# A change to a kernel

A Trainium2 kernel in Tile. Each change is traced through the code before it is run; then its result is given, and at the end why.

## The inputs

The reference program's inputs, by name, type and shape:

~~~text
x: float32 [16, 128, 512]
ctx_1024: float32 [16, 2048, 512]
L0_xattn_wq: float32 [512, 512]
L0_xattn_bq: float32 [512]
L0_xattn_wk: float32 [512, 512]
L0_xattn_bk: float32 [512]
L0_xattn_wv: float32 [512, 512]
L0_xattn_bv: float32 [512]
L0_xattn_wo: float32 [512, 512]
L0_xattn_bo: float32 [512]
L0_attn_in_proj_w: float32 [2048, 512]
L0_attn_conv_w: float32 [1024, 4]
L0_attn_conv_b: float32 [1024]
L0_attn_x_proj_w: float32 [64, 1024]
L0_attn_dt_proj_w: float32 [1024, 32]
L0_attn_dt_proj_b: float32 [1024]
L0_attn_A_log: float32 [1024, 16]
L0_attn_D: float32 [1024]
L0_attn_out_proj_w: float32 [512, 1024]
L0_attn_mlp_w1: float32 [2048, 512]
L0_attn_mlp_b1: float32 [2048]
L0_attn_mlp_w2: float32 [512, 2048]
L0_attn_mlp_b2: float32 [512]
L0_attn_norm1_w: float32 [512]
L0_ffn_cond: float32 [4, 2048, 256]
L0_ffn_mask: float32 [4, 2048]
L0_ffn_W_shared: float32 [512, 512]
L0_ffn_W_expert: float32 [512, 512]
L0_ffn_W_gate: float32 [512, 7]
L0_ffn_bias: float32 [512]
~~~

## The kernel

This version passes the check below. Parts that the changes do not touch are left out, as marked.

~~~python
from contextlib import ExitStack
import concourse.bass as bass
import concourse.tile as tile
from concourse import mybir
from concourse._compat import with_exitstack
from concourse.masks import make_identity
FP = mybir.dt.float32
AF = mybir.ActivationFunctionType
ALU = mybir.AluOpType
AX = mybir.AxisListType
PSUM = bass.MemoryType.PSUM
DRAM = bass.MemoryType.DRAM
P = 128
B, NQ, D, S = 16, 128, 512, 2048
H, HD = 16, 32
KC = D // P
SB = S // 512
DI, DS, DTR = 1024, 16, 32
EC = DI // P
DFF = 2048
FC = DFF // P
GB = 2
GT = GB * NQ
MB = 2
MT = MB * NQ
NE = 7
NH = 4
@with_exitstack
def perceiver_layer(ctx: ExitStack, tc: tile.TileContext, a: dict, out: bass.AP):
    nc = tc.nc
    const = ctx.enter_context(tc.tile_pool(name="const", bufs=1))
    dram = ctx.enter_context(tc.tile_pool(name="dram", bufs=1, space=DRAM))
    ident = const.tile([P, P], FP, tag="ident", name="ident")
    make_identity(nc, ident)
    def const_in(name, shape):
        t = const.tile(shape, FP, tag=name, name=name)
        nc.gpsimd.dma_start(t, a[name])
        return t
    def row_in(pool, name):
        t = pool.tile([P, D], FP, tag=name, name=name)
        nc.gpsimd.dma_start(t, a[name].partition_broadcast(P))
        return t
    x1d = dram.tile([B, NQ, D], FP, tag="x1d", name="x1d")
    zd = dram.tile([B, NQ, D], FP, tag="zd", name="zd")
    bcd = dram.tile([B // GB, 2 * DS, GT], FP, tag="bcd", name="bcd")
    mv = const.tile([P, B, 2], FP, tag="mv", name="mv")
    rstd = const.tile([P, B], FP, tag="rstd", name="rstd")
    mvz = const.tile([P, B, 2], FP, tag="mvz", name="mvz")
    def moments(pool, dst, src):
        st = pool.tile([P, 6], FP, tag="st", name="st", bufs=4)
        nc.vector.bn_stats(st, src)
        nc.vector.bn_aggr(dst, st)
    def mean_square(pool, dst, m):
        n = m.shape[1]
        nc.vector.tensor_tensor(dst, m[:, :, 0], m[:, :, 0], ALU.mult)
        nc.vector.tensor_tensor(dst, dst, m[:, :, 1], ALU.add)
    def inv_sqrt(pool, dst, src, eps):
        n = src.shape[1]
        v, y, t = (pool.tile([P, MB], FP, tag=k, name=k)[:, 0:n] for k in ("rv", "ry", "rt"))
        nc.vector.tensor_scalar_add(v, src, eps)
        nc.scalar.activation(y, v, AF.Ln)
        nc.scalar.activation(y, y, AF.Exp, scale=-0.5)
        nc.vector.tensor_tensor(t, y, y, ALU.mult)
        nc.vector.tensor_tensor(t, t, v, ALU.mult)
        nc.vector.tensor_scalar(t, t, -0.5, 1.5, ALU.mult, ALU.add)
        nc.vector.tensor_tensor(dst, y, t, ALU.mult)
    NG = B // GB
    NU = B * SB * 4
    LAG = 22
    NF = B // MB
    with ExitStack() as es:
        acon = es.enter_context(tc.tile_pool(name="acon", bufs=1))
        keep = es.enter_context(tc.tile_pool(name="keep", bufs=2))
        ssm = es.enter_context(tc.tile_pool(name="ssm", bufs=2))
        psum = es.enter_context(tc.tile_pool(name="psum", bufs=1, space=PSUM))
        att = es.enter_context(ExitStack())
        pool = att.enter_context(tc.tile_pool(name="att", bufs=2))
        es.enter_context(tc.manual_schedule())
        def acon_in(name, shape, src=None):
            t = acon.tile(shape, FP, tag=name, name=name)
            nc.gpsimd.dma_start(t, a[name] if src is None else src)
            return t
        banks = [psum.tile([P, 512], FP, tag=f"s{j}", name=f"bank{j}") for j in range(4)]
        avp = psum.tile([P, 4, P], FP, tag="av", name="avp")
        hst = [psum.tile([P, NH // 2, GT], FP, tag=f"h{i}", name=f"hst{i}") for i in range(2)]
        kvp = psum.tile([P, 512], FP, tag="kv", name="kvp")
        wk = pool.tile([P, KC, 512], FP, tag="wk", name="wk", bufs=1)
        wv = pool.tile([P, KC, 512], FP, tag="wv", name="wv", bufs=1)
# ... lines 89 to 91 left out
        bo = row_in(acon, "bo")
        scale = float(HD) ** -0.5
        nc.vector.tensor_scalar_mul(bq, bq, scale)
        ctx_t, kts, vts, qts, prs, pts, avs, stats, xts, wq_t, wo_t = ({} for _ in range(11))
        def heads(ps):
            return ps.rearrange("p (k q) -> p k q", q=P)
        def load_ctx(g):
            t = pool.tile([P, KC, 512], FP, tag="ctx", name=f"ctx{g}")
            nc.sync.dma_start(t, a["ctxT"][g // SB, g % SB])
            ctx_t[g] = t
        def load_w(i, b):
            t = keep.tile([P, KC, 512], FP, tag="wqo", name=f"wqo{i}_{b}", bufs=1)
            nc.sync.dma_start(t, a["wqkvo"][i])
            return t
        def load_x(b):
            t = keep.tile([P, D], FP, tag="x", name=f"x{b}", bufs=6)
            nc.sync.dma_start(t, a["x"][b])
            xts[b] = t
        def split(u):
            return u // 16, u // 4 % 4, u % 4
        def k_mm(u):
            hg = u % 4
            for kc in range(KC):
                nc.tensor.matmul(
                    kvp,
                    wk[:, kc, hg * P : (hg + 1) * P],
                    ctx_t[u // 4][:, kc, :],
                    start=(kc == 0),
                    stop=(kc == KC - 1),
                )
        def k_out(u):
            hg = u % 4
            t = pool.tile([P, 512], FP, tag="kt", name=f"kt{u}")
            nc.vector.tensor_scalar(t, kvp, bk[:, hg : hg + 1], None, ALU.add)
            kts[u] = t
        def v_mm(u):
            hg = u % 4
            for c in range(4):
                for kc in range(KC):
                    nc.tensor.matmul(
                        kvp[:, c * P : (c + 1) * P],
                        ctx_t[u // 4][:, kc, c * P : (c + 1) * P],
                        wv[:, kc, hg * P : (hg + 1) * P],
                        start=(kc == 0),
                        stop=(kc == KC - 1),
                    )
        def v_out(u):
            t = pool.tile([P, 512], FP, tag="v", name=f"v{u}", bufs=3)
            nc.scalar.copy(t, kvp)
            vts[u] = t
        def scores(u):
            b, sb, hg = split(u)
            for j in range(4):
                rows = slice(j * HD, (j + 1) * HD)
                nc.tensor.matmul(
                    banks[j], qts[b][rows, hg, :], kts[u][rows, :], start=True, stop=True
                )
            del kts[u]
        def maxima(u):
            b, sb, hg = split(u)
            for j in range(4):
                nc.vector.tensor_reduce(
                    stats[b][0][j][:, sb, hg : hg + 1], banks[j], AX.X, ALU.max, negate=True
                )
        def exps(u):
            b, sb, hg = split(u)
            nm, sm = stats[b]
            pr = pool.tile([P, 4, 512], FP, tag="pr", name=f"pr{u}", bufs=1)
# ... lines 160 to 169 left out
        def turn(u, i):
            ps = heads(banks[i])
            for j in range(4):
                nc.tensor.transpose(ps[:, j, :], prs[u][:, j, i * P : (i + 1) * P], ident)
            pT = pool.tile([P, 4, P], FP, tag="pT", name="pT", bufs=4)
            if i % 2 == 0:
                nc.vector.tensor_copy(pT, ps)
            else:
                nc.scalar.copy(pT, ps)
            pts[u, i] = pT
        def weighted(u):
# ... lines 181 to 193 left out
            if hg == 3:
                t = keep.tile([P, 4, P], FP, tag="avs", name=f"avs{b}_{sb}", bufs=5)
                nc.scalar.copy(t, avp)
                avs[b, sb] = t
        def normal(b):
# ... lines 199 to 201 left out
            xn = pool.tile([P, D], FP, tag="xn", name="xn", bufs=1)
# ... lines 203 to 207 left out
            nm = [keep.tile([P, SB, 4], FP, tag=f"nm{j}", name=f"nm{b}_{j}") for j in range(4)]
            sm = keep.tile([P, SB, H], FP, tag="sm", name=f"sm{b}")
            stats[b] = nm, sm
        def turned(b, ps):
            xn = xts.pop((b, "n"))
            for kc in range(KC):
                nc.tensor.transpose(heads(ps)[:, kc, :], xn[:, kc * P : (kc + 1) * P], ident)
            xnT = pool.tile([P, KC, P], FP, tag="xnT", name="xnT", bufs=1)
            nc.vector.tensor_copy(xnT, heads(ps))
            xts[b, "t"] = xnT
        def queries(b, ps):
# ... lines 219 to 229 left out
            qT = pool.tile([P, KC, P], FP, tag="qT", name=f"qT{b}")
# ... lines 231 to 239 left out
        def joined(b):
            parts, sm = stats[b]
            nm = keep.tile([P, SB, H], FP, tag="nm", name=f"nm{b}")
# ... lines 243 to 247 left out
            lo = keep.tile([P, 1, H], FP, tag="lo", name="lo")
# ... lines 249 to 257 left out
        def spread_out(b, sb):
            fx = keep.tile([P, H, HD], FP, tag="fx", name="fx")
            nc.gpsimd.tensor_copy(fx, stats[b][:, sb, :].unsqueeze(2).to_broadcast([P, H, HD]))
            fxs[b, sb] = fx.rearrange("p h d -> p (h d)")
        def scaled(b, sb, ps):
            fx = fxs.pop((b, sb))
            for hg in range(4):
                nc.tensor.transpose(heads(ps)[:, hg, :], fx[:, hg * P : (hg + 1) * P], ident)
            t = avs.pop((b, sb))
            if sb == 0:
                aT = keep.tile([P, KC, P], FP, tag="aT", name="aT", bufs=1)
                avs[b] = aT
                nc.vector.tensor_tensor(aT, t, heads(ps), ALU.mult)
            else:
                nc.vector.tensor_tensor(t, t, heads(ps), ALU.mult)
                nc.gpsimd.tensor_tensor(avs[b], avs[b], t, ALU.add)
        def attended(b, ps):
            aT, wo, x = avs.pop(b), wo_t.pop(b), xts[b]
            for kc in range(KC):
                nc.tensor.matmul(
                    ps, aT[:, kc, :], wo[:, kc, :], start=(kc == 0), stop=(kc == KC - 1)
                )
            nc.vector.tensor_tensor(x, x, ps, ALU.add)
            nc.sync.dma_start(x1d[b], x)
            moments(keep, mv[:, b, :], x)
            inv_sqrt(keep, rstd[:, b : b + 1], mv[:, b, 1:2], 1e-5)
# ... lines 284 to 291 left out
        def bt(t):
            return t.rearrange("p (b t) -> p b t", b=GB)
        def load_win(g, i):
            t = ssm.tile([P, KC, P], FP, tag="ws", name=f"win{g}_{i}", bufs=4)
            nc.sync.dma_start(t, a["win"][i // 4][:, :, (i % 4) * P : (i % 4 + 1) * P])
            wts_in[g, i] = t
        def load_wout(g, i, ec):
            t = ssm.tile([P, KC, P], FP, tag="ws", name=f"wout{g}_{i}_{ec}", bufs=4)
            nc.sync.dma_start(t.rearrange("p a b -> p (a b)"), a["wout"][:, ec, :])
            wts_in[g, i, ec] = t.rearrange("p a b -> p (a b)")
        def normed(b):
            x = xts[b]
            nc.vector.tensor_scalar(
                x, x, mv[:, b, 0:1], rstd[:, b : b + 1], ALU.subtract, ALU.mult
            )
        def z_turned(b, ps):
            g, i = divmod(b, GB)
            if i == 0:
                zTs[g] = ssm.tile([P, KC, GT], FP, tag="zT", name=f"zT{g}", bufs=1)
            for kc in range(KC):
                nc.tensor.transpose(heads(ps)[:, kc, :], xts[b][:, kc * P : (kc + 1) * P], ident)
            nc.scalar.copy(zTs[g][:, :, i * NQ : (i + 1) * NQ], heads(ps))
        def in_proj(g, i, ps):
            w = wts_in.pop((g, i))
            for kc in range(KC):
                nc.tensor.matmul(
                    ps, w[:, kc, :], zTs[g][:, kc, :], start=(kc == 0), stop=(kc == KC - 1)
                )
        def x_part(g, ec, ps):
            ps = ps[:, 0:GT]
            in_proj(g, ec, ps)
            t = ssm.tile([P, GT], FP, tag="xa", name=f"xa{g}_{ec}", bufs=10)
# ... lines 324 to 326 left out
            for k in (2, 1, 0):
                s = 3 - k
                nc.vector.scalar_tensor_tensor(
                    bt(t)[:, :, s:],
                    bt(ps)[:, :, 0 : NQ - s],
                    convw[:, ec, k : k + 1],
                    bt(t)[:, :, s:],
                    ALU.mult,
                    ALU.add,
                )
            xas[g, ec] = t
        def z_part(g, ec, ps):
            ps = ps[:, 0:GT]
            in_proj(g, EC + ec, ps)
            t = ssm.tile([P, GT], FP, tag="zs", name=f"zs{g}_{ec}", bufs=16)
            nc.scalar.copy(t, ps)
            zss[g, ec] = t
        def silus(g, ts):
            for ec in range(EC):
                nc.scalar.activation(ts[g, ec], ts[g, ec], AF.Silu)
            nc.scalar.preload_act_table_set("natural_log_exp_and_others")
        def x_proj(g, ps):
            ps = ps[0 : DTR + 2 * DS, 0:GT]
            for ec in range(EC):
                nc.tensor.matmul(
                    ps, xproj[:, ec, :], xas[g, ec], start=(ec == 0), stop=(ec == EC - 1)
                )
            xd = ssm.tile([DTR + 2 * DS, GT], FP, tag="xd", name=f"xd{g}")
            nc.vector.tensor_copy(xd, ps)
            nc.sync.dma_start(bcd[g], xd[DTR:, :])
            xds[g] = xd
        def load_bc(g, q):
            for base in (0, DS):
                t = ssm.tile([P, NH, GT], FP, tag="bc", name=f"bc{g}_{q}_{base}", bufs=8)
                rows = bcd[g, base + q * NH : base + (q + 1) * NH, :]
                nc.sync.dma_start(
                    t.rearrange("p n t -> p (n t)"),
                    rows.rearrange("n t -> (n t)").partition_broadcast(P),
                )
                bcs[g, q, base > 0] = t
        def dt_first(g, ec, ps):
            ps = ps[:, 0:GT]
            nc.tensor.matmul(
                ps, dtproj[:, ec * P : (ec + 1) * P], xds[g][0:DTR, :], start=True, stop=True
            )
            e = ssm.tile([P, GT], FP, tag="e", name="e", bufs=1)
            nc.scalar.activation(e, ps, AF.Abs, bias=dtb[:, ec : ec + 1])
            nc.scalar.activation(e, e, AF.Exp, scale=-1.0)
            dt = ssm.tile([P, GT], FP, tag="dt", name="dt")
            nc.vector.tensor_scalar(dt, ps, dtb[:, ec : ec + 1], 0.0, ALU.add, ALU.max)
            u = ssm.tile([P, GT], FP, tag="u", name="u", bufs=1)
            nc.gpsimd.tensor_scalar(u, e, 1.0, 1.0, ALU.mult, ALU.add)
            dts[g, ec] = dt, e, u
        def dt_second(g, ec):
            dt, e, u = dts[g, ec]
            nc.vector.scalar_tensor_tensor(e, u, 1.0, e, ALU.subtract, ALU.subtract)
            nc.scalar.activation(u, u, AF.Ln)
            nc.gpsimd.tensor_tensor(dt, dt, e, ALU.subtract)
            nc.gpsimd.tensor_tensor(dt, dt, u, ALU.add)
            dx = ssm.tile([P, GT], FP, tag="dx", name="dx")
            nc.gpsimd.tensor_tensor(dx, dt, xas[g, ec], ALU.mult)
            dts[g, ec] = dt, dx
        def inputs(g, r):
# ... lines 390 to 392 left out
            for i in range(2):
                w = ssm.tile([P, NH // 2, GT], FP, tag="w", name=f"w{i}", bufs=6)
# ... lines 395 to 401 left out
        def anew(i):
            nc.vector.memset(hst[i].rearrange("p n (b t) -> p (n b) t", b=GB)[:, :, 0:1], 0.0)
        def decays(g, r, i):
# ... lines 405 to 414 left out
            if q == 0 and i == 1:
                y = ssm.tile([P, GT], FP, tag="y", name="y")
                nc.scalar.activation(y, xas[g, ec], AF.Copy, scale=dskip[:, ec : ec + 1])
                ys[g, ec] = y
        def scan(g, r, i):
# ... lines 420 to 431 left out
            elif (q, i) == (0, 1):
                s = ssm.tile([P, 2, GT], FP, tag="ysum", name="ysum", bufs=1)
# ... lines 434 to 438 left out
            if (q, i) == (3, 1):
# ... lines 440 to 442 left out
                nc.gpsimd.tensor_tensor(y, y, s[:, 1, :], ALU.add)
                nc.gpsimd.tensor_tensor(zss[g, ec], y, zss[g, ec], ALU.mult)
                del ysum[g, ec], xas[g, ec], dts[g, ec]
        def projected(g, i, ps):
            b = g * GB + i
            x = xts.pop(b)
            for ec in range(EC):
                nc.tensor.matmul(
                    ps,
                    zss[g, ec][:, i * NQ : (i + 1) * NQ],
                    wts_in.pop((g, i, ec)),
                    start=(ec == 0),
                    stop=(ec == EC - 1),
                )
                if ec + 4 < EC:
                    load_wout(g, i, ec + 4)
            nc.vector.tensor_tensor(x, x, ps, ALU.add)
            moments(keep, mvz[:, b, :], x)
            if b // MB == NF - 1:
                xrs[b] = x
            else:
                nc.sync.dma_start(zd[b], x)
            done.add(b)
        fpool, fcs, xrs, hss, mTs, fTs, accs, stage, done = [], {}, {}, {}, {}, {}, {}, {}, set()
        wfs, turn_of = {}, [0]
        def open_ffn():
            p = es.enter_context(tc.tile_pool(name="ffn", bufs=1))
            fpool.append(p)
            def put_in(name, src, shape):
                t = p.tile(shape, FP, tag=name, name=name)
                nc.gpsimd.dma_start(t, src)
                fcs[name] = t
            put_in("normw", a["normw"].partition_broadcast(P), [P, D])
            put_in("b1", a["b1"], [P, FC])
            put_in("b2", a["b2"].partition_broadcast(P), [P, D])
            put_in("wg", a["wg"], [P, KC, NE])
            put_in("fbias", a["fbias"].partition_broadcast(P), [P, D])
            put_in("wsh", a["wsh"], [P, KC, D])
        def load_wex():
            fcs["wex"] = keep.tile([P, KC, D], FP, tag="wqo", name="wex", bufs=1)
            nc.sync.dma_start(fcs["wex"], a["wex"])
        def bank():
            t = (banks[0], banks[1], avp.rearrange("p k q -> p (k q)"), kvp)[turn_of[0] % 4]
            turn_of[0] += 1
            return t
        def seqs(m):
            return [(i, m * MB + i) for i in range(MB)]
        def load_wf(m, k, q):
            for i in range(2):
                t = fpool[0].tile([P, 1024], FP, tag="wf", name=f"wf{m}_{k}_{q}_{i}", bufs=4)
                if k == 1:
                    t = t.rearrange("p (a b) -> p a b", b=256)
                    nc.sync.dma_start(t, a["w1"][q][:, :, i * 256 : (i + 1) * 256])
                else:
                    t = t.rearrange("p (a b) -> p a b", b=512)
                    nc.sync.dma_start(t, a["w2"][:, q * 4 + i * 2 : q * 4 + i * 2 + 2, :])
                wfs[m, k, q, i] = t
        def load_z(m):
            for i, b in seqs(m):
                assert b in done
                xrs[b] = fpool[0].tile([P, D], FP, tag="xr", name=f"xr{b}", bufs=4)
                nc.sync.dma_start(xrs[b], zd[b])
        def load_x1(m):
            for i, b in seqs(m):
                t = keep.tile([P, H, HD], FP, tag="fx", name=f"x1_{b}")
                stage[b, "x1"] = t.rearrange("p h d -> p (h d)")
                nc.sync.dma_start(stage[b, "x1"], x1d[b])
        def small(name, shape):
            return fpool[0].tile(shape, FP, tag=name, name=name, bufs=2)
        def z_norm(m):
            ms, r = small("ms", [P, MB]), small("rz", [P, MB])
            mean_square(keep, ms, mvz[:, m * MB : (m + 1) * MB, :])
            inv_sqrt(keep, r, ms, 1e-6)
            for i, b in seqs(m):
                nc.vector.scalar_tensor_tensor(
                    xrs[b], xrs[b], r[:, i : i + 1], fcs["normw"], ALU.mult, ALU.mult
                )
        def turned_in(src, b, key):
            ps = bank()
            for kc in range(KC):
                nc.tensor.transpose(heads(ps)[:, kc, :], src[:, kc * P : (kc + 1) * P], ident)
            stage[b, key] = ps
        def turned_out(m, key, dst):
            t = fpool[0].tile([P, KC, MT], FP, tag=key, name=f"{key}{m}")
            dst[m] = t
            for i, b in seqs(m):
                copy = nc.vector.tensor_copy if i else nc.scalar.copy
                copy(t[:, :, i * NQ : (i + 1) * NQ], heads(stage.pop((b, key))))
        def hidden(m, q):
            if q == 0:
                turn_of[0] += 2
            ps = [bank(), bank()]
            for j in range(4):
                w = wfs[m, 1, q, j // 2]
                for kc in range(KC):
                    nc.tensor.matmul(
                        ps[j // 2][:, j % 2 * MT : (j % 2 + 1) * MT],
                        w[:, kc, j % 2 * P : (j % 2 + 1) * P],
                        mTs[m][:, kc, :],
                        start=(kc == 0),
                        stop=(kc == KC - 1),
                    )
            stage[m, q] = ps
        def gelus(m, q):
            ps = stage.pop((m, q))
            t = fpool[0].tile([P, 4, MT], FP, tag="hs", name=f"hs{m}_{q}", bufs=4)
            for j in range(4):
                fc = q * 4 + j
                nc.scalar.activation(
                    t[:, j, :],
                    ps[j // 2][:, j % 2 * MT : (j % 2 + 1) * MT],
                    AF.Gelu,
                    bias=fcs["b1"][:, fc : fc + 1],
                )
            nc.scalar.preload_act_table_set("natural_log_exp_and_others")
            hss[m, q] = t
        def second(m, q):
            if q == 0:
                accs[m] = [bank(), bank()]
            for j in range(4):
                for i in range(MB):
                    nc.tensor.matmul(
                        accs[m][i],
                        hss[m, q][:, j, i * NQ : (i + 1) * NQ],
                        wfs[m, 2, q, j // 2][:, j % 2, :],
                        start=(q == 0 and j == 0),
                        stop=(q == 3 and j == 3),
                    )
        def with_b2(m):
            for i, b in seqs(m):
                nc.gpsimd.tensor_tensor(xrs[b], xrs[b], fcs["b2"], ALU.add)
        def mlp_sum(m):
            mv2 = small("mv2", [P, MB, 2])
            for i, b in seqs(m):
                nc.vector.tensor_tensor(xrs[b], xrs[b], accs[m][i], ALU.add)
                moments(keep, mv2[:, i, :], xrs[b])
            r, ms = small("r2", [P, MB]), small("ms", [P, MB])
            mean_square(keep, ms, mv2)
            inv_sqrt(keep, r, ms, 1e-6)
            stage[m, "r2"] = r
        def mlp_norm(m):
            mv3, r, r3 = small("mv3", [P, MB, 2]), stage.pop((m, "r2")), small("r3", [P, MB])
            for i, b in seqs(m):
                nc.vector.scalar_tensor_tensor(
                    xrs[b], xrs[b], r[:, i : i + 1], fcs["normw"], ALU.mult, ALU.mult
                )
                nc.vector.tensor_tensor(xrs[b], xrs[b], stage.pop((b, "x1")), ALU.add)
                moments(keep, mv3[:, i, :], xrs[b])
            inv_sqrt(keep, r3, mv3[:, :, 1], 1e-5)
            stage[m, "r3"] = mv3, r3
        def flat_tile(name):
            return keep.tile([P, 4, P], FP, tag="avs", name=name, bufs=5).rearrange(
                "p a b -> p (a b)"
            )
        def last_norm(m):
            mv3, r3 = stage.pop((m, "r3"))
            for i, b in seqs(m):
                xf = flat_tile(f"xf{b}")
                nc.vector.tensor_scalar(
                    xf, xrs[b], mv3[:, i, 0:1], r3[:, i : i + 1], ALU.subtract, ALU.mult
                )
                nc.gpsimd.tensor_tensor(xrs[b], xrs[b], fcs["fbias"], ALU.add)
                stage[b, "xf"] = xf
        def gate(m):
            ps = bank()[:, 0 : MB * 8].rearrange("p (i e) -> p i e", e=8)[:, :, 0:NE]
            for i in range(MB):
                for kc in range(KC):
                    nc.tensor.matmul(
                        ps[:, i, :],
                        fTs[m][:, kc, i * NQ : (i + 1) * NQ],
                        fcs["wg"][:, kc, :],
                        start=(kc == 0),
                        stop=(kc == KC - 1),
                    )
            stage[m, "g"] = ps
        def gated(m):
            pg = stage.pop((m, "g"))
            gm, gs = small("gm", [P, MB, 1]), small("gs", [P, MB, 1])
            sc, top = small("sc", [P, MB, 8]), small("top", [P, MB, 8])
            nc.vector.tensor_reduce(gm, pg, AX.X, ALU.max)
            nc.vector.memset(sc, 0.0)
            nc.vector.tensor_tensor(
                sc[:, :, 0:NE], pg, gm.to_broadcast([P, MB, NE]), ALU.subtract
            )
            nc.scalar.activation(sc[:, :, 0:NE], sc[:, :, 0:NE], AF.Exp)
            nc.vector.tensor_reduce(gs, sc[:, :, 0:NE], AX.X, ALU.add)
            nc.vector.reciprocal(gs, gs)
            nc.vector.tensor_tensor(
                sc[:, :, 0:NE], sc[:, :, 0:NE], gs.to_broadcast([P, MB, NE]), ALU.mult
            )
            for i in range(MB):
                nc.vector.max(top[:, i, :], sc[:, i, :])
            nc.vector.tensor_tensor(gs, top[:, :, 0:1], top[:, :, 1:2], ALU.add)
            nc.vector.reciprocal(gs, gs)
            nc.vector.tensor_tensor(
                top[:, :, 0:2], top[:, :, 0:2], gs.to_broadcast([P, MB, 2]), ALU.mult
            )
            nc.vector.tensor_tensor(gs, top[:, :, 0:1], top[:, :, 1:2], ALU.add)
            stage[m, "gs"] = gs
        def experts(m, i):
            b = m * MB + i
            ps = [bank(), bank()]
            for t, w in zip(ps, (fcs["wex"], fcs["wsh"])):
                for kc in range(KC):
                    nc.tensor.matmul(
                        t,
                        fTs[m][:, kc, i * NQ : (i + 1) * NQ],
                        w[:, kc, :],
                        start=(kc == 0),
                        stop=(kc == KC - 1),
                    )
            stage[b, "e"] = ps
        def result(m, i):
            b = m * MB + i
            pe, psh = stage.pop((b, "e"))
            r = flat_tile(f"res{b}")
            nc.vector.scalar_tensor_tensor(
                r, pe, stage[m, "gs"][:, i, :], xrs[b], ALU.mult, ALU.add
            )
            nc.vector.tensor_tensor(r, r, psh, ALU.add)
            nc.sync.dma_start(out[b], r)
        units = []
        def unit(loads=(), pe=(), post=()):
            units.append(([*loads], [*pe], [*post]))
        def call(f, *xs):
            return lambda: f(*xs)
        def turn_unit(m, loads):
            unit(
                loads,
                [call(z_norm, m)] + [lambda i=i, b=b: turned_in(xrs[b], b, "mT") for i, b in seqs(m)],
                [call(turned_out, m, "mT", mTs)],
            )
        def hidden_units(m, also):
            for q in range(4):
                unit([call(load_wf, m, 1, q)], [call(hidden, m, q)], [call(gelus, m, q)])
                if also:
                    units[-1][2].extend(
                        [[call(mlp_norm, m - 1)], [call(last_norm, m - 1)], [], []][q]
                    )
            if also:
                units[-1][1].extend(turn_f(m - 1))
                units[-1][2].append(call(turned_out, m - 1, "fT", fTs))
        def turn_f(m):
            return [
                lambda i=i, b=b: turned_in(stage.pop((b, "xf")), b, "fT") for i, b in seqs(m)
            ]
        def expert_units(m):
            for i in range(MB):
                unit((), [call(experts, m, i)], [call(result, m, i)])
            units[-2][1].insert(0, call(gate, m))
            units[-2][2].insert(0, call(gated, m))
        def second_units(m):
            for q in range(4):
                unit([call(load_wf, m, 2, q)], [call(second, m, q)])
            units[-4][0].append(call(load_x1, m))
            units[-2][2].append(call(with_b2, m))
            units[-1][2].append(call(mlp_sum, m))
        def feed(k):
            if k + 1 < len(units):
                for f in units[k + 1][0]:
                    f()
            if k:
                for f in units[k - 1][2]:
                    f()
            if k < len(units):
                for f in units[k][1]:
                    f()
        unit((), [call(load_z, 0)])
        turn_unit(0, ())
        for m in range(NF - 1):
            hidden_units(m, m > 0)
            if m:
                expert_units(m - 1)
            second_units(m)
            if m < NF - 2:
                units[-4][0].append(call(load_z, m + 1))
                units[-3][2].append(call(z_norm, m + 1))
                units[-2][1].extend(
                    lambda i=i, b=b: turned_in(xrs[b], b, "mT") for i, b in seqs(m + 1)
                )
                units[-2][2].append(call(turned_out, m + 1, "mT", mTs))
        feeds = len(units)
        m = NF - 1
        units[-1][2].extend([call(mlp_norm, m - 1), call(last_norm, m - 1)])
        unit((), turn_f(m - 1), [call(turned_out, m - 1, "fT", fTs)])
        expert_units(m - 1)
        turn_unit(m, ())
        hidden_units(m, False)
        second_units(m)
        units[-1][2].extend([call(mlp_norm, m), call(last_norm, m)])
        unit()
        unit((), turn_f(m), [call(turned_out, m, "fT", fTs)])
        unit()
        expert_units(m)
        early, late, loads = ({} for _ in range(3))
        def put(where, u, f):
            where.setdefault(u, []).append(f)
        for b in range(B):
            s = 16 * b
            if b:
                put(loads, s - 8, lambda b=b: load_x(b))
                put(loads, s - 8, lambda b=b: wq_t.update({b: load_w(0, b)}))
                put(early, s - 6, lambda b=b: normal(b))
                put(late, s - 5, lambda ps, b=b: turned(b, ps))
                put(late, s - 4, lambda ps, b=b: queries(b, ps))
            e = s + 16
            put(loads, e - 2, lambda b=b: wo_t.update({b: load_w(3, b)}))
            put(early, e + 1, lambda b=b: joined(b))
            for sb in range(SB):
                put(early, e + 1 + sb, lambda b=b, sb=sb: spread_out(b, sb))
                put(late, e + 2 + sb, lambda ps, b=b, sb=sb: scaled(b, sb, ps))
            put(late, e + 6, lambda ps, b=b: attended(b, ps))
            put(early, e + 7, lambda b=b: normed(b))
            put(late, e + 8, lambda ps, b=b: z_turned(b, ps))
        for g in range(NG):
            p = 32 * (g + 1)
            for ec in range(EC):
                put(loads, p + 8 + ec, lambda g=g, ec=ec: load_win(g, ec))
                put(loads, p + 8 + ec, lambda g=g, ec=ec: load_win(g, EC + ec))
                put(late, p + 9 + ec, lambda ps, g=g, ec=ec: x_part(g, ec, ps))
                put(late, p + 9 + ec, lambda ps, g=g, ec=ec: z_part(g, ec, ps))
            put(early, p + 17, lambda g=g: silus(g, xas))
            put(late, p + 18, lambda ps, g=g: x_proj(g, ps))
            for q in range(4):
                put(loads, p + 19 + q, lambda g=g, q=q: load_bc(g, q))
            put(early, p + 19, lambda g=g: silus(g, zss))
            s = p + LAG
            for ec in range(EC):
                put(late, s - 3 + 4 * ec, lambda ps, g=g, ec=ec: dt_first(g, ec, ps))
                put(early, s - 2 + 4 * ec, lambda g=g, ec=ec: dt_second(g, ec))
            for i in range(GB):
                for ec in range(4):
                    put(loads, s + 32 + 2 * i, lambda g=g, i=i, ec=ec: load_wout(g, i, ec))
                put(late, s + 33 + 2 * i, lambda ps, g=g, i=i: projected(g, i, ps))
        load_x(0)
        nc.sync.dma_start(wk, a["wqkvo"][1])
        load_ctx(0)
        nc.sync.dma_start(wv, a["wqkvo"][2])
        wo = load_w(3, -1)
        nc.scalar.preload_act_table_set("natural_log_exp_and_others")
        nc.scalar.activation(aneg, aneg, AF.Exp)
        nc.vector.tensor_scalar_mul(aneg, aneg, -1.0)
        bvx = keep.tile([P, KC, P], FP, tag="fx", name="bvx")
        nc.vector.tensor_copy(bvx, bv.unsqueeze(2).to_broadcast([P, KC, P]))
        k_mm(0)
        k_out(0)
        v_mm(0)
        v_out(0)
        ps = banks[0]
        for kc in range(KC):
            nc.tensor.matmul(ps, bvx[:, kc, :], wo[:, kc, :], start=(kc == 0), stop=(kc == KC - 1))
        nc.vector.tensor_tensor(bo, bo, ps, ALU.add)
        wq_t[0] = load_w(0, 0)
        load_ctx(1)
# ... lines 797 to 803 left out
        for u in range(last):
            live = u < NU
            g, r = divmod(u - 32 - LAG, 32)
            scans = 0 <= g < NG
            for f in loads.get(u, ()):
                f()
            if u % 4 == 3 and u // 4 + 2 < B * SB:
                load_ctx(u // 4 + 2)
            if scans:
                decays(g, r, 0)
            if u > NU:
                while fed < feeds * (u - NU) // (last - 1 - NU):
                    feed(fed)
                    fed += 1
            if live:
                scores(u)
            if 1 <= u <= NU:
                weighted(u - 1)
            if u == NU:
                att.close()
                open_ffn()
            if u == NU + 8:
                load_wex()
            if live:
                maxima(u)
            if u + 1 < NU:
                k_mm(u + 1)
            for f in early.get(u, ()):
                f()
            if live:
                exps(u)
            if scans:
                scan(g, r, 0)
            if u + 1 < NU:
                k_out(u + 1)
            if live:
                for i in range(4):
                    turn(u, i)
            if scans:
                decays(g, r, 1)
            for i, f in enumerate(late.get(u, ())):
                f(banks[i % 4 if live else 2 + i % 2])
            if u + 1 < NU:
                v_mm(u + 1)
            if scans:
# ... lines 849 to 860 left out
    def rows(m):
        return m.reshape(-1, P, m.shape[1]).transpose(1, 0, 2)
    def chan(v):
        return v.reshape(-1, P).T
    def quarters(m):
        return np.stack([rows(m[:, i * 512 : (i + 1) * 512]) for i in range(4)])
# ... lines 867 to 897 left out
def kernel(**inputs):
# ... lines 899 to 904 left out
    for name, arr in laid.items():
        arrays[f"in_{name}_dram"] = arr
        args[name] = nc.dram_tensor(
            f"in_{name}_dram", arr.shape, mybir.dt.from_np(arr.dtype), kind="ExternalInput"
        ).ap()
    out = nc.dram_tensor("out_0_dram", (B, NQ, D), FP, kind="ExternalOutput").ap()
# ... lines 911 to 915 left out
~~~

## The check

Each version is built for the chip and then run in the instruction-level simulator with its race detector on. The run must end, and the outputs must be finite and agree with the reference within bounds. A version can fail by a data race, a semaphore race, a deadlock, NaN or inf, wrong values, a read of memory that it has not written, or a refusal by the build. The simulator fills memory that was never written with NaN and refuses most reads of bytes that still belong to an earlier tile. Tile gives a tile its slot at its first write; tiles of one tag take their slots in the order in which the code first writes them, while other ready work may be reordered; a deadlock over slots is found when the kernel is built. The race detector takes semaphore waits and drains, with what follows from them, as order. Queue order serves between TensorE's matmuls and transposes, except in the row-tile case below; on another engine it does not order a compute instruction's write after an earlier compute instruction's read, whatever the distance. It also counts as data races, when nothing orders them, two engines on one PSUM bank and 32-partition quadrant, reads included; two matmuls from different row tiles of one tiling mode into one bank and quadrant; and two Pool instructions in which different Q7 cores both read or both write the same 16 partitions, the cores being counted from each operand's start partition. A wait on an engine's compute instruction covers its earlier compute instructions. Most reads of SBUF or PSUM bytes last written under another tensor's name are refused, padding included.

## Change 1, to the kernel above

~~~diff
--- before.py
+++ after.py
@@ -351,7 +351,7 @@
                 nc.tensor.matmul(
                     ps, xproj[:, ec, :], xas[g, ec], start=(ec == 0), stop=(ec == EC - 1)
                 )
-            xd = ssm.tile([DTR + 2 * DS, GT], FP, tag="xd", name=f"xd{g}")
+            xd = ssm.tile([DTR + 2 * DS, GT], FP, tag="xd", name=f"xd{g}", bufs=1)
             nc.vector.tensor_copy(xd, ps)
             nc.sync.dma_start(bcd[g], xd[DTR:, :])
             xds[g] = xd
@@ -470,14 +470,19 @@
             fpool.append(p)
             def put_in(name, src, shape):
                 t = p.tile(shape, FP, tag=name, name=name)
-                nc.gpsimd.dma_start(t, src)
+                nc.sync.dma_start(t, src)
                 fcs[name] = t
-            put_in("normw", a["normw"].partition_broadcast(P), [P, D])
+            turned_pair(0)
+            load_wf(0, 1, 0)
             put_in("b1", a["b1"], [P, FC])
-            put_in("b2", a["b2"].partition_broadcast(P), [P, D])
-            put_in("wg", a["wg"], [P, KC, NE])
-            put_in("fbias", a["fbias"].partition_broadcast(P), [P, D])
-            put_in("wsh", a["wsh"], [P, KC, D])
+            load_wf(0, 1, 1)
+        def load_rows():
+            for name in ("b2", "fbias"):
+                fcs[name] = fpool[0].tile([P, D], FP, tag=name, name=name)
+                nc.sync.dma_start(fcs[name], a[name].partition_broadcast(P))
+            for name, n in (("wg", NE), ("wsh", D)):
+                fcs[name] = fpool[0].tile([P, KC, n], FP, tag=name, name=name)
+                nc.sync.dma_start(fcs[name], a[name])
         def load_wex():
             fcs["wex"] = keep.tile([P, KC, D], FP, tag="wqo", name="wex", bufs=1)
             nc.sync.dma_start(fcs["wex"], a["wex"])
@@ -497,10 +502,16 @@
                     t = t.rearrange("p (a b) -> p a b", b=512)
                     nc.sync.dma_start(t, a["w2"][:, q * 4 + i * 2 : q * 4 + i * 2 + 2, :])
                 wfs[m, k, q, i] = t
+        def load_normw():
+            fcs["normw"] = acon.tile([P, D], FP, tag="bo", name="normw")
+            nc.sync.dma_start(fcs["normw"], a["normw"].partition_broadcast(P))
         def load_z(m):
             for i, b in seqs(m):
                 assert b in done
-                xrs[b] = fpool[0].tile([P, D], FP, tag="xr", name=f"xr{b}", bufs=4)
+                if m:
+                    xrs[b] = fpool[0].tile([P, D], FP, tag="xr", name=f"xr{b}", bufs=4)
+                else:
+                    xrs[b] = keep.tile([P, D], FP, tag="x", name=f"xr{b}", bufs=6)
                 nc.sync.dma_start(xrs[b], zd[b])
         def load_x1(m):
             for i, b in seqs(m):
@@ -508,7 +519,7 @@
                 stage[b, "x1"] = t.rearrange("p h d -> p (h d)")
                 nc.sync.dma_start(stage[b, "x1"], x1d[b])
         def small(name, shape):
-            return fpool[0].tile(shape, FP, tag=name, name=name, bufs=2)
+            return keep.tile(shape, FP, tag=name, name=name, bufs=2)
         def z_norm(m):
             ms, r = small("ms", [P, MB]), small("rz", [P, MB])
             mean_square(keep, ms, mvz[:, m * MB : (m + 1) * MB, :])
@@ -517,17 +528,25 @@
                 nc.vector.scalar_tensor_tensor(
                     xrs[b], xrs[b], r[:, i : i + 1], fcs["normw"], ALU.mult, ALU.mult
                 )
-        def turned_in(src, b, key):
-            ps = bank()
+        def turned_in(src, b, key, ps=None):
+            ps = bank() if ps is None else ps
             for kc in range(KC):
                 nc.tensor.transpose(heads(ps)[:, kc, :], src[:, kc * P : (kc + 1) * P], ident)
             stage[b, key] = ps
-        def turned_out(m, key, dst):
-            t = fpool[0].tile([P, KC, MT], FP, tag=key, name=f"{key}{m}")
-            dst[m] = t
+        def x_turned(m, ii):
+            for i in ii:
+                b = m * MB + i
+                turned_in(stage.pop((b, "xf")), b, "fT")
+            for i in ii:
+                b = m * MB + i
+                fTs[b] = fpool[0].tile([P, KC, NQ], FP, tag=f"fT{i}", name=f"fT{b}")
+                nc.vector.tensor_copy(fTs[b], heads(stage.pop((b, "fT"))))
+        def turned_pair(m):
+            t = fpool[0].tile([P, KC, MT], FP, tag="mT", name=f"mT{m}")
+            mTs[m] = t
             for i, b in seqs(m):
                 copy = nc.vector.tensor_copy if i else nc.scalar.copy
-                copy(t[:, :, i * NQ : (i + 1) * NQ], heads(stage.pop((b, key))))
+                copy(t[:, :, i * NQ : (i + 1) * NQ], heads(stage.pop((b, "mT"))))
         def hidden(m, q):
             if q == 0:
                 turn_of[0] += 2
@@ -559,86 +578,95 @@
         def second(m, q):
             if q == 0:
                 accs[m] = [bank(), bank()]
-            for j in range(4):
-                for i in range(MB):
-                    nc.tensor.matmul(
-                        accs[m][i],
-                        hss[m, q][:, j, i * NQ : (i + 1) * NQ],
-                        wfs[m, 2, q, j // 2][:, j % 2, :],
-                        start=(q == 0 and j == 0),
-                        stop=(q == 3 and j == 3),
-                    )
+            order = [(j, i) for j in range(4) for i in range(MB)]
+            if q == 3:
+                order.sort(key=lambda ji: ji[1])
+            for j, i in order:
+                nc.tensor.matmul(
+                    accs[m][i],
+                    hss[m, q][:, j, i * NQ : (i + 1) * NQ],
+                    wfs[m, 2, q, j // 2][:, j % 2, :],
+                    start=(q == 0 and j == 0),
+                    stop=(q == 3 and j == 3),
+                )
         def with_b2(m):
             for i, b in seqs(m):
                 nc.gpsimd.tensor_tensor(xrs[b], xrs[b], fcs["b2"], ALU.add)
-        def mlp_sum(m):
-            mv2 = small("mv2", [P, MB, 2])
-            for i, b in seqs(m):
-                nc.vector.tensor_tensor(xrs[b], xrs[b], accs[m][i], ALU.add)
-                moments(keep, mv2[:, i, :], xrs[b])
-            r, ms = small("r2", [P, MB]), small("ms", [P, MB])
+        def mlp_sum(m, ii):
+            n = len(ii)
+            mv2, r, ms = small("mv2", [P, n, 2]), small("r2", [P, n]), small("ms", [P, n])
+            for j, i in enumerate(ii):
+                x = xrs[m * MB + i]
+                nc.vector.tensor_tensor(x, x, accs[m][i], ALU.add)
+                moments(keep, mv2[:, j, :], x)
             mean_square(keep, ms, mv2)
             inv_sqrt(keep, r, ms, 1e-6)
-            stage[m, "r2"] = r
-        def mlp_norm(m):
-            mv3, r, r3 = small("mv3", [P, MB, 2]), stage.pop((m, "r2")), small("r3", [P, MB])
-            for i, b in seqs(m):
+            stage[m, *ii, "r2"] = r
+        def mlp_norm(m, ii):
+            n, r = len(ii), stage.pop((m, *ii, "r2"))
+            mv3, r3 = small("mv3", [P, n, 2]), small("r3", [P, n])
+            for j, i in enumerate(ii):
+                b = m * MB + i
+                x = xrs[b]
                 nc.vector.scalar_tensor_tensor(
-                    xrs[b], xrs[b], r[:, i : i + 1], fcs["normw"], ALU.mult, ALU.mult
-                )
-                nc.vector.tensor_tensor(xrs[b], xrs[b], stage.pop((b, "x1")), ALU.add)
-                moments(keep, mv3[:, i, :], xrs[b])
+                    x, x, r[:, j : j + 1], fcs["normw"], ALU.mult, ALU.mult
+                )
+                nc.vector.tensor_tensor(x, x, stage.pop((b, "x1")), ALU.add)
+                moments(keep, mv3[:, j, :], x)
             inv_sqrt(keep, r3, mv3[:, :, 1], 1e-5)
-            stage[m, "r3"] = mv3, r3
+            stage[m, *ii, "r3"] = mv3, r3
         def flat_tile(name):
             return keep.tile([P, 4, P], FP, tag="avs", name=name, bufs=5).rearrange(
                 "p a b -> p (a b)"
             )
-        def last_norm(m):
-            mv3, r3 = stage.pop((m, "r3"))
-            for i, b in seqs(m):
+        def last_norm(m, ii):
+            mv3, r3 = stage.pop((m, *ii, "r3"))
+            for j, i in enumerate(ii):
+                b = m * MB + i
                 xf = flat_tile(f"xf{b}")
                 nc.vector.tensor_scalar(
-                    xf, xrs[b], mv3[:, i, 0:1], r3[:, i : i + 1], ALU.subtract, ALU.mult
+                    xf, xrs[b], mv3[:, j, 0:1], r3[:, j : j + 1], ALU.subtract, ALU.mult
                 )
                 nc.gpsimd.tensor_tensor(xrs[b], xrs[b], fcs["fbias"], ALU.add)
                 stage[b, "xf"] = xf
-        def gate(m):
-            ps = bank()[:, 0 : MB * 8].rearrange("p (i e) -> p i e", e=8)[:, :, 0:NE]
-            for i in range(MB):
+        def gate(m, ii):
+            n = len(ii)
+            ps = bank()[:, 0 : n * 8].rearrange("p (i e) -> p i e", e=8)[:, :, 0:NE]
+            for j, i in enumerate(ii):
                 for kc in range(KC):
                     nc.tensor.matmul(
-                        ps[:, i, :],
-                        fTs[m][:, kc, i * NQ : (i + 1) * NQ],
+                        ps[:, j, :],
+                        fTs[m * MB + i][:, kc, :],
                         fcs["wg"][:, kc, :],
                         start=(kc == 0),
                         stop=(kc == KC - 1),
                     )
-            stage[m, "g"] = ps
-        def gated(m):
-            pg = stage.pop((m, "g"))
-            gm, gs = small("gm", [P, MB, 1]), small("gs", [P, MB, 1])
-            sc, top = small("sc", [P, MB, 8]), small("top", [P, MB, 8])
+            stage[m, *ii, "g"] = ps
+        def gated(m, ii):
+            n, pg = len(ii), stage.pop((m, *ii, "g"))
+            gm, gs = small("gm", [P, n, 1]), small("gs", [P, n, 1])
+            sc, top = small("sc", [P, n, 8]), small("top", [P, n, 8])
             nc.vector.tensor_reduce(gm, pg, AX.X, ALU.max)
             nc.vector.memset(sc, 0.0)
             nc.vector.tensor_tensor(
-                sc[:, :, 0:NE], pg, gm.to_broadcast([P, MB, NE]), ALU.subtract
+                sc[:, :, 0:NE], pg, gm.to_broadcast([P, n, NE]), ALU.subtract
             )
             nc.scalar.activation(sc[:, :, 0:NE], sc[:, :, 0:NE], AF.Exp)
             nc.vector.tensor_reduce(gs, sc[:, :, 0:NE], AX.X, ALU.add)
             nc.vector.reciprocal(gs, gs)
             nc.vector.tensor_tensor(
-                sc[:, :, 0:NE], sc[:, :, 0:NE], gs.to_broadcast([P, MB, NE]), ALU.mult
-            )
-            for i in range(MB):
-                nc.vector.max(top[:, i, :], sc[:, i, :])
+                sc[:, :, 0:NE], sc[:, :, 0:NE], gs.to_broadcast([P, n, NE]), ALU.mult
+            )
+            for j in range(n):
+                nc.vector.max(top[:, j, :], sc[:, j, :])
             nc.vector.tensor_tensor(gs, top[:, :, 0:1], top[:, :, 1:2], ALU.add)
             nc.vector.reciprocal(gs, gs)
             nc.vector.tensor_tensor(
-                top[:, :, 0:2], top[:, :, 0:2], gs.to_broadcast([P, MB, 2]), ALU.mult
+                top[:, :, 0:2], top[:, :, 0:2], gs.to_broadcast([P, n, 2]), ALU.mult
             )
             nc.vector.tensor_tensor(gs, top[:, :, 0:1], top[:, :, 1:2], ALU.add)
-            stage[m, "gs"] = gs
+            for j, i in enumerate(ii):
+                stage[m * MB + i, "gs"] = gs[:, j, :]
         def experts(m, i):
             b = m * MB + i
             ps = [bank(), bank()]
@@ -646,7 +674,7 @@
                 for kc in range(KC):
                     nc.tensor.matmul(
                         t,
-                        fTs[m][:, kc, i * NQ : (i + 1) * NQ],
+                        fTs[b][:, kc, :],
                         w[:, kc, :],
                         start=(kc == 0),
                         stop=(kc == KC - 1),
@@ -657,7 +685,7 @@
             pe, psh = stage.pop((b, "e"))
             r = flat_tile(f"res{b}")
             nc.vector.scalar_tensor_tensor(
-                r, pe, stage[m, "gs"][:, i, :], xrs[b], ALU.mult, ALU.add
+                r, pe, stage.pop((b, "gs")), xrs[b], ALU.mult, ALU.add
             )
             nc.vector.tensor_tensor(r, r, psh, ALU.add)
             nc.sync.dma_start(out[b], r)
@@ -670,33 +698,28 @@
             unit(
                 loads,
                 [call(z_norm, m)] + [lambda i=i, b=b: turned_in(xrs[b], b, "mT") for i, b in seqs(m)],
-                [call(turned_out, m, "mT", mTs)],
-            )
-        def hidden_units(m, also):
+                [call(turned_pair, m)],
+            )
+        both = tuple(range(MB))
+        def hidden_units(m):
             for q in range(4):
                 unit([call(load_wf, m, 1, q)], [call(hidden, m, q)], [call(gelus, m, q)])
-                if also:
-                    units[-1][2].extend(
-                        [[call(mlp_norm, m - 1)], [call(last_norm, m - 1)], [], []][q]
-                    )
-            if also:
-                units[-1][1].extend(turn_f(m - 1))
-                units[-1][2].append(call(turned_out, m - 1, "fT", fTs))
-        def turn_f(m):
-            return [
-                lambda i=i, b=b: turned_in(stage.pop((b, "xf")), b, "fT") for i, b in seqs(m)
-            ]
+            if m:
+                units[-4][2].append(call(mlp_norm, m - 1, both))
+                units[-3][2].append(call(last_norm, m - 1, both))
+                units[-1][1].insert(0, call(x_turned, m - 1, both))
         def expert_units(m):
             for i in range(MB):
                 unit((), [call(experts, m, i)], [call(result, m, i)])
-            units[-2][1].insert(0, call(gate, m))
-            units[-2][2].insert(0, call(gated, m))
+            units[-2][1].insert(0, call(gate, m, both))
+            units[-2][2].insert(0, call(gated, m, both))
         def second_units(m):
             for q in range(4):
                 unit([call(load_wf, m, 2, q)], [call(second, m, q)])
             units[-4][0].append(call(load_x1, m))
             units[-2][2].append(call(with_b2, m))
-            units[-1][2].append(call(mlp_sum, m))
+            if m < NF - 1:
+                units[-1][2].append(call(mlp_sum, m, both))
         def feed(k):
             if k + 1 < len(units):
                 for f in units[k + 1][0]:
@@ -707,10 +730,8 @@
             if k < len(units):
                 for f in units[k][1]:
                     f()
-        unit((), [call(load_z, 0)])
-        turn_unit(0, ())
         for m in range(NF - 1):
-            hidden_units(m, m > 0)
+            hidden_units(m)
             if m:
                 expert_units(m - 1)
             second_units(m)
@@ -720,20 +741,22 @@
                 units[-2][1].extend(
                     lambda i=i, b=b: turned_in(xrs[b], b, "mT") for i, b in seqs(m + 1)
                 )
-                units[-2][2].append(call(turned_out, m + 1, "mT", mTs))
-        feeds = len(units)
+                units[-2][2].append(call(turned_pair, m + 1))
+        units[0][0].clear()
+        units[1][0].clear()
+        feeds = len(units) - 1
         m = NF - 1
-        units[-1][2].extend([call(mlp_norm, m - 1), call(last_norm, m - 1)])
-        unit((), turn_f(m - 1), [call(turned_out, m - 1, "fT", fTs)])
+        units[-1][1].append(call(z_norm, m))
+        turn_unit(m, ())
+        units[-1][1].pop(0)
+        hidden_units(m)
         expert_units(m - 1)
-        turn_unit(m, ())
-        hidden_units(m, False)
         second_units(m)
-        units[-1][2].extend([call(mlp_norm, m), call(last_norm, m)])
-        unit()
-        unit((), turn_f(m), [call(turned_out, m, "fT", fTs)])
-        unit()
-        expert_units(m)
+        for i in both:
+            units[-1][1].extend(call(f, m, (i,)) for f in (mlp_sum, mlp_norm, last_norm))
+        for i in both:
+            units[-1][1].extend([call(x_turned, m, (i,)), call(gate, m, (i,))])
+            units[-1][1].extend([call(experts, m, i), call(gated, m, (i,)), call(result, m, i)])
         early, late, loads = ({} for _ in range(3))
         def put(where, u, f):
             where.setdefault(u, []).append(f)
@@ -774,6 +797,11 @@
                 for ec in range(4):
                     put(loads, s + 32 + 2 * i, lambda g=g, i=i, ec=ec: load_wout(g, i, ec))
                 put(late, s + 33 + 2 * i, lambda ps, g=g, i=i: projected(g, i, ps))
+        put(loads, NU - 20, load_normw)
+        put(loads, NU - 5, lambda: load_z(0))
+        put(early, NU - 3, lambda: z_norm(0))
+        for i, b in seqs(0):
+            put(late, NU - 1, lambda ps, b=b: turned_in(xrs[b], b, "mT", ps))
         load_x(0)
         nc.sync.dma_start(wk, a["wqkvo"][1])
         load_ctx(0)
@@ -815,6 +843,8 @@
                 while fed < feeds * (u - NU) // (last - 1 - NU):
                     feed(fed)
                     fed += 1
+            if u == NU + 1:
+                load_rows()
             if live:
                 scores(u)
             if 1 <= u <= NU:
~~~

### Trace

1. The diff, hunk by hunk.
- `xd` gets `bufs=1`.
- `open_ffn` moves to the sync queue. It now calls `turned_pair(0)`, `load_wf(0, 1, 0)` and `load_wf(0, 1, 1)` and loads `b1`. `load_rows` loads `b2`, `fbias`, `wg` and `wsh` at u = NU + 1.
- `load_normw` places `normw` in `acon` under tag `bo`.
- `load_z(0)` uses `keep` tag `x` (6 slots); later m keep tag `xr`.
- `small` moves to `keep`.
- `turned_in` accepts a bank; `x_turned` and `turned_pair` replace `turned_out`; `fT` becomes two tags of half size.
- `second` reorders its matmuls for q = 3.
- `mlp_sum`, `mlp_norm`, `last_norm`, `gate` and `gated` take a tuple `ii`.
- Unit building: the first two units go, `feeds = len(units) - 1`, and the tail is folded into the last unit.
- New entries in `loads`, `early` and `late` for m = 0.

2. `xd` with one slot. `dt_first(g, ec)` reads it at s - 3 + 4·ec = p + 19 … p + 47. The next `x_proj` writes at p + 32 + 18 = p + 50. The store to `bcd` is issued right after the write. The slot is free in time.

3. Small tiles in `keep`. Eight tags of at most 16 bytes, two slots each, padded to 32, give 512 bytes; `sc` and `top` give 4 × 64 = 256. The sum is 768 bytes, while `xd` gives back 256 × 4 = 1024 bytes per partition. No growth if that padding holds, and small growth otherwise. In the later phase `ffn` loses `normw`, and `fT` keeps 4 KiB in all.

4. Are six `x` slots enough at `load_z(0)`, u = 251? `projected` for g = 5 (s = 214) comes at 247 and 249, so b = 10 and 11 are gone. Live are 12, 13, 14 and 15; two more make six. `done` holds 0 and 1 since u = 87 and 89. Closed by `x = xts.pop(b)`.

5. `normw` over `bo`, at u = 236. The printed uses of `bo` are at the start; its per-sequence use lies in left-out lines (normal or queries), so that is not judged. `z_norm(0)` at 253 reads `normw` after the load.

6. Banks for m = 0. `late[255]` holds `dt_first(6, 3)` (243 + 12), then the two `turned_in` calls, on banks 0, 1 and 2. At u = 256 `turned_pair(0)` reads banks 1 and 2 in `open_ffn`, before `late[256]` writes bank 2. Nothing printed overwrites them between.

7. Bank rotation. `hidden(0, 0)` starts at turn 2: `avp`, `kvp`; then banks 0, 1 and so on; `second(0, 0)` takes turns 10 and 11 (`avp`, `kvp`), and the transposes for m = 1 take 12 and 13 (banks 0, 1). In a middle trip, m = 1, `x_turned` takes 22 and 23 (`avp`, `kvp`) after `gelus(1, 1)` was emitted; `hidden(1, 3)` takes 24 and 25; the gate 26; the experts 27 and 28, after the post `gelus(1, 3)`. Each reader is emitted before the next writer. The reordered q = 3 in `second` opens no new group, since `start` is true only at q = 0.

8. The feed schedule has changed, so other shared tags must be replayed. Units: m = 0 gives 4 + 4 = 8; m = 1…6 give 4 + 2 + 4 = 10 each; 68 in all, so `feeds` = 67. Before, two more units stood in front and `feeds` was 70. `last` is in left-out lines, but the largest printed key is `projected(7, 1)` at s + 35 = 278 + 35 = 313, so `last` is at least 314. With 314 the divisor `last - 1 - NU` is 57.

9. Feeds with divisor 57: u = 257: 67 // 57 = 1, feed(0). u = 258: 134 // 57 = 2, feed(1). u = 259: 201 // 57 = 3, feed(2). u = 260: 268 // 57 = 4, feed(3). `feed(3)` runs the loads of `units[4]`, which is `second(0, 0)`; these include `units[-4][0].append(call(load_x1, m))`. So `load_x1(0)` is emitted at u = 260, before `early[260]`. Any divisor from 57 to 67, that is `last` up to 324, gives the same step.

10. Does `load_x1(0)` meet another user of its tag? It takes two tiles of `tag="fx"` from `keep`, whose default is two slots. `spread_out(15, sb)` writes `fx` at `put(early, e + 1 + sb, …)` with e = 256: 257, 258, 259, 260. `scaled(15, sb)` reads at 258, 259, 260, 261. The first-write order is therefore fx(15,1) at 258, fx(15,2) at 259, x1_0 and x1_1 at u = 260 in the feed, then fx(15,3) in early 260.

11. Replay of the slots. x1_0 takes the slot of fx(15,1), freed by the transposes of `scaled(15, 1)` at late 259. x1_1 takes the slot of fx(15,2), freed by `scaled(15, 2)` at late 260. fx(15,3) then needs x1_0 to be released. The last reader of x1_0 is `nc.vector.tensor_tensor(x, x, stage.pop((b, "x1")), ALU.add)` in `mlp_norm(0, both)`, a post of `hidden(1, 0)`, `units[8]`, several feeds later.

12. Can `mlp_norm(0)` run first? On VectorE, `scaled(15, 3)` at late 261 stands ahead of it: `nc.vector.tensor_tensor(t, t, heads(ps), ALU.mult)`. That waits for the TensorE transposes of fx(15,3), which wait for the Pool copy that needs the slot. `tc.manual_schedule()` makes each engine issue its instructions in the order written, so `mlp_norm(0)` cannot go ahead of `scaled(15, 3)`. There is a data tie as well: `hidden` and `second` for m = 0 stand behind those transposes on TensorE, whose matmuls go in program order. The cycle is closed: fx(15,3) → release of x1_0 → `mlp_norm(0)` → `scaled(15, 3)` → fx(15,3).

13. Did the old order avoid it? With 70 feeds, `load_x1(0)` was in feed(5). At u = 260, 280 // 57 = 4 allows only feeds 0 to 3; at u = 261, 350 // 57 = 6 brings feed(5). fx(15,3) was first written at 260, ahead of x1_0, and x1_1 merely waited for late 261. The removal of two leading units moves the load past that line.

14. Remaining places. `z_norm(7)` is appended to unit 67, which lies beyond the 67 feeds of the loop, so `xrs[14]` and `xrs[15]` are set by 313. `turn_unit(7)` loses its own `z_norm` by `pop(0)`. `load_rows` at u = 257 precedes `with_b2`. `stage.pop((b, "gs"))` matches the keys written in `gated`.

15. Forecast. The one fault found is the slot cycle on `fx` at u = 260, which does not depend on timing, only on code order and on `last` being at most 324. Nothing printed suggests a larger `last`. Tile should report the cycle as the kernel is built, before any value is computed.

Verdict before the run: it deadlocks (chance of passing: 7 in 100).

### Result

The version deadlocked.

~~~text
DeadlockException: Deadlock detected!
Tile fx_28237 (needed by I-28238, InstTensorCopy from kernel.py::260) is waiting for a slot of tag 'fx' (without tag= or offset=, a tile's tag is its name) of pool 'keep' (bufs=2); all of that tag's slots are held by x1_0_28207, x1_1_28209.
Tile wf0_2_3_0_28322 (needed by I-28323, InstDMACopy from kernel.py::503) is waiting for a slot of tag 'wf' of pool 'ffn' (bufs=4); all of that tag's slots are held by wf0_2_1_0_28267, wf0_2_1_1_28269, wf0_2_2_0_28310, wf0_2_2_1_28312.
If the tiles on a line above must be live at the same time, raise bufs= for their tag or give some of them another tag.
  line 941, in kernel: with tile.TileContext(nc) as tc:
~~~

## Trying a fix

Steps 10 to 12 found this fault: fx_28237 is the third `spread_out(15, sb)` copy after `x1_0_28207` and `x1_1_28209` took both `fx` slots. `wf0_2_3_0` is a consequence: `second(0, 1)` and `second(0, 2)` stand behind the blocked transposes. A repair must write that `fx` tile first.

~~~diff
--- before.py
+++ after.py
@@ -717,5 +717,5 @@
             for q in range(4):
                 unit([call(load_wf, m, 2, q)], [call(second, m, q)])
-            units[-4][0].append(call(load_x1, m))
+            units[-3][0].append(call(load_x1, m))
             units[-2][2].append(call(with_b2, m))
             if m < NF - 1:
~~~

For m = 0 the loads of `second(0, 1)` run in `feed(4)`. With the divisor 57 that is u = 261, after `early[260]`; a larger `last` only delays it. `x1_1` then waits for the transposes of `scaled(15, 3)`, which need nothing behind it. `mlp_norm` still follows the load for every m, and no slot is added. The remaining risk is a second fault among the moved banks, or in left-out lines. Chance of passing: 84 in 100.

The patched version passed the check.

The pass bears out the order fault on `fx`; the patch was not run on a chip. It cures the cycle by moving one load. It gives up one feed of lead for `x1` at every m, though only m = 0 deadlocked. "A repair must write that `fx` tile first" is too strict: by the same replay a third `fx` slot, where space allows, would also break this cycle; it was not run. "the third `spread_out(15, sb)` copy": sb = 3 is the fourth. The figure u = 261 rests on the left-out `last`.

## Why change 1 failed

The check gives the deciding rule: tiles of one tag are first written in the order of the code, so a short-lived tile written late cannot pass two long-lived ones that hold both slots. Before the change, the two leading units and 70 feeds kept `load_x1(0)` behind the last `spread_out`, likely by one trip of the loop, with nothing in the code to state that order.

On a chip. The build stops while the instructions are being ordered, so no program exists and nothing reaches a chip.

The trace in hindsight. Steps 8 to 11 and the VectorE order in step 12 decided it. Step 12 errs in "`hidden` and `second` for m = 0 stand behind those transposes": with divisor 57 all four `hidden(0, q)` are emitted by u = 260 and `second(0, 0)` in feed(4) at u = 261, before late 261; only `second(0, 1)` to `second(0, 3)` stand behind. Its "data tie" is TensorE queue order. Step 6 errs in "before `late[256]` writes bank 2": no printed `put` fills `late[256]`. The divisor rested on the left-out `last`; the result fits the bound of 324. Step 5 left the use of `bo` open; the patched version keeps `normw` there and passes.

To carry over. When a change drops or shifts units of a feed schedule, replay the first-write order of every tag that the fed work shares with the main loop. Check whether a long-lived tile now takes its slot ahead of a short-lived one whose reader comes before the long-lived tile's release.
